# A change to a kernel

A Trainium2 kernel in raw Bass. Each change is traced through the code before it is run; then its result is given, and at the end why.

## The inputs

The reference program's inputs, by name, type and shape:

~~~text
L0_attn_x: float32 [4, 1024, 256]
L0_attn_W_kvd: float32 [256, 64]
L0_attn_b_kvd: float32 [64]
L0_attn_W_ku: float32 [64, 2048]
L0_attn_b_ku: float32 [2048]
L0_attn_W_vu: float32 [64, 2048]
L0_attn_b_vu: float32 [2048]
L0_attn_W_kr: float32 [64, 1024]
L0_attn_b_kr: float32 [1024]
L0_attn_W_qd: float32 [256, 192]
L0_attn_b_qd: float32 [192]
L0_attn_W_qu: float32 [192, 2048]
L0_attn_b_qu: float32 [2048]
L0_attn_W_qr: float32 [192, 1024]
L0_attn_b_qr: float32 [1024]
L0_attn_W_o: float32 [2048, 256]
L0_attn_b_o: float32 [256]
L0_ffn_weight: float32 [256, 256]
L0_ffn_bias: float32 [256]
~~~

## The kernel

This version passes the check below. Parts that the changes do not touch are left out, as marked.

~~~python
from contextlib import ExitStack
import numpy as np
import concourse.bass as bass
from concourse import mybir
F32 = mybir.dt.float32
F32R = mybir.dt.float32r
BF16 = mybir.dt.bfloat16
ACT = mybir.ActivationFunctionType
ALU = mybir.AluOpType
AX = mybir.AxisListType
ds = bass.ds
P = 128
NB, SEQ, HID = 4, 1024, 256
NH, HD, RD = 16, 128, 64
KVC, QC = 64, 192
NT = SEQ // P
HALF = SEQ // 2
PAIRS = NH // 2
# ... lines 19 to 21 left out
LONG_SHORT = tuple((NT - 1 - n, n) for n in range(NT // 2))
BLOCKS = len(LONG_SHORT)
# ... lines 24 to 28 left out
KEY_COLUMN = {qt: P if qt == 4 else 0 for qt in range(NT)}
assert all((long + 2) // 2 + (short + 2) // 2 == GROUPS for long, short in LONG_SHORT)
ROPE_K, QUERY_X, QUERY_Y = range(3)
PROJ_ITEMS = 3
ROPE_OPS, HI_OPS = 10, 4
LN_PIECES = 4
# ... lines 35 to 41 stand in the diff
              (6, 2, 2): (("linear", 0),), (6, 3, 2): (("linear", 1),), (7, 3, 0): (("natural", 0),), (7, 3, 2): (("natural", 1),)}
def ring_entries():
    entries = list(PROLOGUE)
    for g in range(STEPS * BLOCKS):
        m, n = divmod(g, BLOCKS)
        b, pair = divmod(m, PAIRS)
# ... lines 48 to 53 stand in the diff
    return entries
ENTRIES = ring_entries()
ITEM = {entry: i for i, entry in enumerate(ENTRIES)}
# ... lines 57 to 60 left out
WP_COLS = 2 * WQ + 2 * WK
WV_COLS = 2 * 2 * HID
B_QU, B_KU, B_VU, B_KR, B_QR, B_DOWN = 0, NH, 2 * NH, 3 * NH, 3 * NH + PAIRS, 3 * NH + 2 * PAIRS
COLUMNS = B_DOWN + 2
LOAD_HEADS = 4
# ... lines 66 to 70 left out
def build(nc, x, W_kvd, b_kvd, W_ku, b_ku, W_vu, b_vu, W_kr, b_kr, W_qd, b_qd, W_qu, b_qu, W_qr, b_qr,
          W_o, b_o, W_ffn, b_ffn, cos_t, sin_t, out):
    wp_dram = nc.dram_tensor("wp_scratch", (PAIRS, P, WP_COLS), F32R).ap()
    wv_dram = nc.dram_tensor("wv_scratch", (PAIRS, P, WV_COLS), F32R).ap()
    with ExitStack() as ctx:
        def sb(name, shape, dt=F32):
            return ctx.enter_context(nc.sbuf_tensor(name, shape, dt))
        def sem(name):
            return ctx.enter_context(nc.semaphore(name))
        ident, ident_bf, mask_bf = sb("ident", [P, P]), sb("ident_bf", [P, P], BF16), sb("mask_bf", [P, P], BF16)
        cos, sin = sb("cos", [P, SEQ]), sb("sin", [P, SEQ])
        w_down, ffn_t, bias_out = sb("w_down", [P, 2, QC + KVC]), sb("ffn_t", [P, 2, HID]), sb("bias_out", [P, HID])
        cols = sb("cols", [P, COLUMNS])
        bias_p, wc_a, c0, nat_wc = sb("bias_p", [P, PAIRS, 3]), sb("wc_a", [P, NH]), sb("c0", [P, NH]), sb("nat_wc", [P, KVC + NH])
        x_sb, xn = sb("x_sb", [P, NT, HID]), sb("xn", [P, NT, HID])
        stats, moments = sb("stats", [P, NT, 6]), sb("moments", [P, 3, NT])
        var_eps, log, rstd, newton = (sb(n, [P, NT]) for n in ("var_eps", "log", "rstd", "newton"))
        b_down = cols[:, B_DOWN:B_DOWN + 2]
        xn_t = sb("xn_t", [P, 2, SEQ])
        qa_hi, qa_lo = sb("qa_hi", [P, SEQ], F32R), sb("qa_lo", [P, SEQ], F32R)
        qb_kv_hi, qb_kv_lo = sb("qb_kv_hi", [P, SEQ], F32R), sb("qb_kv_lo", [P, SEQ], F32R)
        qb_stack = sb("qb_stack", [P, SEQ], F32R)
        kv_stack = sb("kv_stack", [P, SEQ], F32R)
        kv_nat = sb("kv_nat", [P, NT, 2 * KVC], F32R)
        c_t = [sb(f"c_t{i}", [P, NT, NH]) for i in range(2)]
# ... lines 96 to 102 stand in the diff
        q_lo = [[sb(f"q_lo0{h}", [P, SEQ], F32R) for h in range(2)]]
        k_hi = [[sb(f"k_hi0{h}", [P, SEQ], F32R) for h in range(2)]]
        k_lo = [[sb(f"k_lo0{h}", [P, SEQ], F32R) for h in range(2)]]
        swapped, k_rope, q_x, q_y = (sb(n, [P, SEQ]) for n in ("swapped", "k_rope", "q_x", "q_y"))
        row_min, row_sum, row_inv = sb("row_min", [P, 8]), sb("row_sum", [P, 4, 2, 2]), sb("row_inv", [P, 4, 2, 2])
        with ExitStack() as early:
# ... lines 109 to 119 stand in the diff
            wv_parts = [sb_early(f"wv_parts{i}", [P, 2, 2, HID], F32R) for i in range(2)]
        probs = [[sb(f"probs{i}{h}", [P, (NT + 1) * P]) for h in range(2)] for i in range(2)]
# ... lines 122 to 129 left out
        ring = [ctx.enter_context(nc.psum_tensor(f"ring{i}", [P, SEQ], F32)) for i in range(2)]
        turn = [ctx.enter_context(nc.psum_tensor(f"turn{i}", [P, 512], F32)) for i in range(2)]
# ... lines 132 to 138 stand in the diff
        norm_step, norm_log, norm_inverse, xn0_ready = sem("norm_step"), sem("norm_log"), sem("norm_inverse"), sem("xn0_ready")
        head_turned, turned_w_ready, fold_full, fold_hi, fold_lo = (
            sem(n) for n in ("head_turned", "turned_w_ready", "fold_full", "fold_hi", "fold_lo"))
        rope_scaled, rope_w_ready = sem("rope_scaled"), sem("rope_w_ready")
        parts_stored = [sem(f"parts_stored{i}") for i in range(3)]
        ffn_step, bias_step, bias_left = sem("ffn_step"), sem("bias_step"), sem("bias_left")
        ring_full = sem("ring_full")
        x_loaded = sem("x_loaded")
        stored = [sem(f"stored{n}") for n in range(BLOCKS)]
        stats_ready, combine_step, log_ready, inverse_ready, refine_step = (
            sem(n) for n in ("stats_ready", "combine_step", "log_ready", "inverse_ready", "refine_step"))
        xn_ready, residual_ready = sem("xn_ready"), sem("residual_ready")
# ... lines 151 to 157 stand in the diff
        swap_done, rope_step, hi_step, k_lo_ready = sem("swap_done"), sem("rope_step"), sem("hi_step"), sem("k_lo_ready")
        min_ready = sem("min_ready")
        exp_ready = sem("exp_ready")
        turn_full, turned_hi, turned_ready = sem("turn_full"), sem("turned_hi"), sem("turned_ready")
        u_full, u_hi_ready, u_ready, u_copied = sem("u_full"), sem("u_hi_ready"), sem("u_ready"), sem("u_copied")
        o_full, inv_ready, acc_half, acc_ready = sem("o_full"), sem("inv_ready"), sem("acc_half"), sem("acc_ready")
# ... lines 164 to 176 stand in the diff
            return ITEM[entry] % 2
        def half_tiles(k):
            return slice(k * NT // 2, (k + 1) * NT // 2)
        def natural_columns(slot):
            return ring[slot][:, 0:NT // 2 * P].rearrange("p (t c) -> p t c", c=P)
        def groups_of(g):
            return [(w, qt, kt, min(2, qt + 1 - kt)) for w, qt in enumerate(LONG_SHORT[g % BLOCKS])
                    for kt in range(0, qt + 1, 2)]
# ... lines 185 to 202 stand in the diff
                    engine.wait_ge(hi_step, m * HI_OPS + n - 5)
                to, a, b, op = (
                    (k_rope[rows, :], k_rope[rows, :], cos[rows, :], ALU.mult),
                    (swapped[rows, :], swapped[rows, :], sin[rows, :], ALU.mult),
# ... lines 207 to 215 stand in the diff
                engine.tensor_tensor(to, a, b, op).then_inc(rope_step, 1)
        def low_keys(engine, m, h):
            rows = (slice(64, P), slice(0, 64))[h]
            if m == 1 and h == 1:
                wait_stored(engine, PAIRS - 2)
                wait_stored(engine, PAIRS - 1)
            engine.wait_ge(rope_step, m * ROPE_OPS + (3 if m == 0 else 9 - 6 * h))
            engine.wait_ge(hi_step, m * HI_OPS + 2 - h)
            engine.tensor_tensor(k_lo[m % 2][h][rows, :], k_rope[rows, :], k_hi[m % 2][h][rows, :].bitcast(F32),
                                 ALU.subtract).then_inc(k_lo_ready, 1)
        @block.sync
        def _(sp):
            def swap(m, which):
                if which == 0:
                    sp.wait_ge(evacuated, m * PROJ_ITEMS + ROPE_K + 1)
                    if m > 0:
                        sp.wait_ge(rope_step, (m - 1) * ROPE_OPS + 8)
                else:
                    sp.wait_ge(evacuated, m * PROJ_ITEMS + PROJ_ITEMS)
                    sp.wait_ge(rope_step, m * ROPE_OPS + 3)
                for rows, source in ((0, k_rope if which == 0 else q_y), (64, k_rope if which == 0 else q_x)):
                    for a, b in ((rows, rows + 32), (rows + 32, rows)):
                        sp.dma_start(swapped[a:a + 32, :], source[b:b + 32, :]).then_inc(swap_done, 16)
# ... lines 239 to 245 left out
            def load_wv(m):
                if m > 1:
                    sp.wait_ge(acc_ready, (m - 1) * BLOCKS * 2)
                if m < PAIRS:
                    wait_stored(sp, m)
                sp.dma_start(wv[m % 2][:, :, :, :].rearrange("p a b c -> p (a b c)").bitcast(F32),
                             wv_dram[ds(m % PAIRS, 1)].rearrange("a p c -> p (a c)").bitcast(F32)).then_inc(wv_loaded, 16)
# ... lines 253 to 263 stand in the diff
                for keys, part in ((k_hi[slot], qb_kv_hi), (k_lo[slot], qb_kv_lo)):
                    sp.dma_start(keys[0][0:64, :].bitcast(F32), part[64:P, :].bitcast(F32)).then_inc(keys_spread[slot], 16)
                    sp.dma_start(keys[1][64:P, :].bitcast(F32), part[64:P, :].bitcast(F32)).then_inc(keys_spread[slot], 16)
# ... lines 267 to 296 left out
            def load_heads(turn):
# ... lines 298 to 331 stand in the diff
            store(NB - 1, 2)
# ... lines 333 to 336 left out
        def _(pool):
            def residual(b):
                if b > 0:
                    pool.wait_ge(xn_ready, b * LN_PIECES)
                else:
                    pool.wait_ge(xn0_ready, 2)
                    pool.wait_ge(bias_left, 1)
                for t in range(NT):
                    pool.tensor_tensor(x_sb[:, t, :], x_sb[:, t, :], bias_out[:, :], ALU.add).then_inc(residual_ready, 1)
# ... lines 346 to 361 left out
            def refine(b):
# ... lines 363 to 372 left out
                pool.tensor_tensor(shift[:, :], moments[:, 0, :], rstd[:, :], ALU.mult).then_inc(refine_step, 1)
# ... lines 374 to 381 stand in the diff
                more = b + 1 < NB
# ... lines 383 to 401 left out
            def rope_columns(p):
# ... lines 403 to 406 left out
                for part in range(2):
                    for h in range(2):
# ... lines 409 to 414 left out
                        else:
                            pool.tensor_tensor(q_to, qr[:, :, head], wq_part(to, 0)[:, h, :, other].bitcast(F32), ALU.subtract)
# ... lines 417 to 432 stand in the diff
            for rows in (slice(0, 64), slice(64, P)):
                load_rope_w(qr[rows, 1, :], W_qr[P:QC, :])
# ... lines 435 to 453 left out
            pool.wait_ge(rope_scaled, 1)
# ... lines 455 to 469 stand in the diff
        def _(act):
            def leave(what, b, k):
                entry = (what, b, k)
                act.wait_ge(ring_full, ITEM[entry] + 1)
                full = ring[slot_of(entry)][:, :]
# ... lines 475 to 481 stand in the diff
            def project_left(m, k):
                entry = ("project", m, k)
                act.wait_ge(ring_full, ITEM[entry] + 1)
                if k == ROPE_K and m > 0:
                    act.wait_ge(k_lo_ready, m * 2)
                if m == 0:
                    act.wait_ge(fold_lo, 2)
                act.activation((k_rope, q_x, q_y)[k][:, :], ring[slot_of(entry)][:, :], ACT.Identity,
                               bias=bias_p[:, ds(m % PAIRS, 1), k]).then_inc(evacuated, 1)
# ... lines 491 to 505 left out
            def next_left(what, b, k):
# ... lines 507 to 514 stand in the diff
                    down_high(b, k)
# ... lines 516 to 518 left out
            def high_keys_of(m):
                if m == 1:
                    wait_stored(act, PAIRS - 2)
                    wait_stored(act, PAIRS - 1)
                act.wait_ge(rope_step, m * ROPE_OPS + 3)
                for h, rows in ((1, slice(0, 64)), (0, slice(64, P))):
                    act.activation(k_hi[m % 2][h][rows, :], k_rope[rows, :], ACT.Identity).then_inc(hi_step, 1)
            def high_queries_of(m, h):
                act.wait_ge(rope_step, m * ROPE_OPS + 7 + h)
                act.activation(q_hi[m % 2][h][:, :], (q_x, q_y)[h][:, :], ACT.Identity).then_inc(hi_step, 1)
# ... lines 529 to 649 left out
            def head_turned_high(i):
                act.wait_ge(head_turned, i + 1)
                if i >= 2:
                    act.wait_ge(fold_full, i - 1)
                act.activation(turned[i % 2][:, 4 * P:4 * P + 1], cols[:, B_KU + i:B_KU + i + 1], ACT.Identity)
                act.activation(turned[i % 2][:, 0:4 * P], turn[i % 2][:, :], ACT.Identity).then_inc(turned_w_ready, 1)
            def folded_high(i):
                p, h = divmod(i, 2)
                act.wait_ge(fold_full, i + 1)
                if p >= 3 and h == 0:
                    wait_stored(act, p - 2)
                f, (parts, values) = fold_ps[i % 2], parts_of(p)
                folded = f[:, 0:130].rearrange("p (b c) -> p b c", b=2)[:, :, 0:64]
                act.activation(wq_part(parts, 0)[:, h, :, 64 * h:64 * h + 64], folded, ACT.Identity, scale=-SCALE)
                act.activation(values[:, h, 0, :], f[:, 256:512], ACT.Identity)
                act.activation(values[0:64, h, 1, :], f[0:64, 256:512], ACT.Identity).then_inc(fold_hi, 1)
            def first_inverse():
                act.wait_ge(norm_step, 5)
                act.activation(log[:, :], var_eps[:, :], ACT.Ln).then_inc(norm_log, 1)
                act.wait_ge(norm_log, 1)
                act.activation(rstd[:, :], log[:, :], ACT.Exp, scale=-0.5).then_inc(norm_inverse, 1)
            def first_apply():
                act.wait_ge(norm_step, NORM_STEPS)
# ... lines 673 to 707 stand in the diff
                sequence(g)
        @block.vector
        def _(dve):
            def leave(what, b, k):
# ... lines 712 to 716 left out
                elif what == "linear":
# ... lines 718 to 720 left out
                    dve.tensor_tensor(x_sb[:, some, :], ring[slot_of(entry)][:, :].rearrange("p (t n) -> p t n", n=HID), x_sb[:, some, :],
                                      ALU.add).then_inc(linear_ready, 1)
# ... lines 723 to 732 stand in the diff
                        dve.wait_ge(x_loaded, b * 16)
# ... lines 734 to 789 left out
            def sequence(g):
                b, pair, n = g // (PAIRS * BLOCKS), g // BLOCKS % PAIRS, g % BLOCKS
                if n == 0:
# ... lines 793 to 795 left out
                    minimum(g, 1)
# ... lines 797 to 802 stand in the diff
                    turned_low(g - 1, 3)
# ... lines 804 to 807 left out
                    accumulate(g - 2, 1, 1)
# ... lines 809 to 814 stand in the diff
                    accumulate(g - 2, 0, 0)
# ... lines 816 to 875 left out
            def bias_columns():
# ... lines 877 to 880 left out
                for rows, k in ((slice(64, P), QUERY_X), (slice(0, 64), QUERY_Y)):
                    dve.tensor_scalar(bias_p[rows, :, k], cols[rows, B_QR:B_QR + PAIRS], -SCALE, None, ALU.mult)
# ... lines 883 to 890 stand in the diff
                dve.tensor_tensor(mean, stats[:, :, 1], stats[:, :, 4], ALU.add)
                dve.tensor_tensor(diff, stats[:, :, 1], stats[:, :, 4], ALU.subtract)
# ... lines 893 to 942 left out
            def value_bias(load):
                dve.wait_ge(wo_loaded[load], 16)
                for h in range(load * LOAD_HEADS, (load + 1) * LOAD_HEADS):
                    bias = cols[:, B_VU + h:B_VU + h + 1]
                    if h == 0:
                        dve.tensor_scalar(bias_acc[:, :], wo[:, h, :], bias, None, ALU.mult).then_inc(bias_step, 1)
                    else:
                        dve.wait_ge(bias_step, h + 1)
                        dve.scalar_tensor_tensor(out=bias_acc[:, :], in0=wo[:, h, :], scalar=bias, in1=bias_acc[:, :], op0=ALU.mult,
                                                 op1=ALU.add).then_inc(bias_step, 1)
            def output_bias():
                dve.wait_ge(b_rows_loaded, 32)
                dve.tensor_tensor(bias_out[:, :], b_rows[:, 0, :], b_rows[:, 1, :], ALU.add).then_inc(bias_step, 1)
            def bias_leave():
                entry = ("bias", 0, 0)
                full = ring[slot_of(entry)]
                dve.wait_ge(bias_step, NH + 2)
                dve.wait_ge(ring_full, ITEM[entry] + 1)
# ... lines 961 to 999 stand in the diff
        @block.tensor
        def _(pe):
# ... lines 1002 to 1019 left out
            def begin(what, b, k):
# ... lines 1021 to 1025 left out
                if what == "transpose":
# ... lines 1027 to 1030 left out
                    for t in range(NT):
                        mm = pe.transpose(to[:, t * P:(t + 1) * P], xn[:, t, k * P:(k + 1) * P], ident[:, :])
                elif what == "down":
                    if k == 0:
# ... lines 1035 to 1044 stand in the diff
                        pe.wait_ge(bias_left, 1)
                    for t in range(NT // 2):
                        tokens = slice((k * NT // 2 + t) * P, (k * NT // 2 + t + 1) * P)
# ... lines 1048 to 1050 left out
                else:
# ... lines 1052 to 1055 left out
                    for t in range(NT // 2):
                        tokens = slice((k * NT // 2 + t) * P, (k * NT // 2 + t + 1) * P)
                        pe.matmul(to[:, t * P:t * P + KVC + NH], down_b[:, tokens], nat_wc[:, :], start=True, stop=False)
                        mm = pe.matmul(to[:, t * P + KVC:t * P + KVC + NH], down_a[:, tokens], wc_a[:, :], start=False, stop=True)
                mm.then_inc(ring_full, 1)
            def project_pair(m, k):
# ... lines 1062 to 1070 stand in the diff
                    else:
                        pe.wait_ge(wp_loaded, m * 16)
                for c in range(2):
                    tokens = slice(c * HALF, (c + 1) * HALF)
# ... lines 1075 to 1174 left out
            def sequence(g):
                b, pair, n = g // (PAIRS * BLOCKS), g // BLOCKS % PAIRS, g % BLOCKS
                if n == 0:
# ... lines 1178 to 1193 left out
                    scores(g, 2, 0)
# ... lines 1195 to 1200 stand in the diff
                    output(g - 2, 1)
# ... lines 1202 to 1204 left out
                    turn_group(g, 1, (g + 1, 0))
# ... lines 1206 to 1211 stand in the diff
                    weigh_group(g - 2, 4)
# ... lines 1213 to 1273 left out
            def turn_head(i):
                load, source = i // LOAD_HEADS, i // LOAD_HEADS % 2
                columns = slice(i % LOAD_HEADS * HD, (i % LOAD_HEADS + 1) * HD)
                to = turn[i % 2]
                if i % LOAD_HEADS == 0:
                    pe.wait_ge(turn_loaded[source], (load // 2 + 1) * (16 * TURN_DMAS))
                if i < 2:
                    pe.wait_ge(cols_ready, 1)
# ... lines 1282 to 1290 stand in the diff
                if i % LOAD_HEADS == 0:
                    pe.wait_ge(wo_loaded[i // LOAD_HEADS], 16)
# ... lines 1293 to 1299 left out
            def biases():
# ... lines 1301 to 1308 left out
                for o in range(2):
                    for k in range(2):
                        mm = pe.transpose(to[:, HALF + k * HID + o * P:HALF + k * HID + (o + 1) * P], ffn_bin[:, o, k * P:(k + 1) * P], ident[:, :])
                mm.then_inc(ring_full, 1)
            pe.wait_ge(ident_made, 2)
            pe.wait_ge(rows_loaded, 16 * ROWS_DMAS)
# ... lines 1315 to 1337 stand in the diff
                sequence(g)
# ... lines 1339 to 1345 left out
    cos, sin = np.cos(angle), np.sin(angle)
# ... lines 1347 to 1362 left out
~~~

## The check

Each version is built for the chip and then run in the instruction-level simulator with its race detector on. The run must end, and the outputs must be finite and agree with the reference within bounds. A version can fail by a data race, a semaphore race, a deadlock, NaN or inf, wrong values, a read of memory that it has not written, or a refusal by the build. The simulator fills memory that was never written with NaN and refuses most reads of bytes that still belong to an earlier tile.

## Change 1, to the kernel above

~~~diff
--- before.py
+++ after.py
@@ -35,7 +35,8 @@
 LN_TILES = NT // LN_PIECES
 COMBINE_STEPS, REFINE_STEPS = 4, 5
 PROLOGUE = (("transpose", 0, 0), ("transpose", 0, 1), ("down", 0, 0), ("down", 0, 1), ("project", 0, ROPE_K), ("project", 0, QUERY_X),
-            ("project", 0, QUERY_Y), ("bias", 0, 0), ("linear", 0, 0), ("linear", 0, 1), ("natural", 0, 0), ("natural", 0, 1))
+            ("project", 0, QUERY_Y), ("bias", 0, 0), ("natural", 0, 0), ("natural", 0, 1))
+FIRST_STEP = {(0, 3): (("linear", 0, 0),), (1, 1): (("linear", 0, 1),)}
 STEPS = NB * PAIRS
 NEXT_PAIR = {(0, 0): (ROPE_K,), (0, 3): (QUERY_X,), (1, 1): (QUERY_Y,)}
 NEXT_BATCH = {(5, 3, 0): (("transpose", 0),), (5, 3, 3): (("transpose", 1),), (6, 0, 3): (("down", 0),), (6, 1, 2): (("down", 1),),
@@ -48,6 +49,7 @@
         for x in range(SCORE_ITEMS):
             if b + 1 < NB:
                 entries += [(what, b + 1, k) for what, k in NEXT_BATCH.get((pair, n, x), ())]
+            entries += FIRST_STEP.get((g, x), ())
             if m + 1 < STEPS:
                 entries += [("project", m + 1, k) for k in NEXT_PAIR.get((n, x), ())]
             entries.append(("score", g, x))
@@ -96,7 +98,7 @@
         shift = sb("shift", [P, NT])
         xn_flat = xn[:, :, :].rearrange("p t n -> p (t n)")
         down_a, down_b = xn_flat[:, 0:SEQ], xn_flat[:, SEQ:2 * SEQ]
-        nat_full = xn_t[:, 0, 0:NT * KVC].rearrange("p (t c) -> p t c", c=KVC)
+        nat_full = down_a[:, 0:NT * KVC].rearrange("p (t c) -> p t c", c=KVC)
         wp = sb("wp", [P, WP_COLS], F32R)
         wv = [sb(f"wv{s}", [P, 2, 2, HID], F32R) for s in range(2)]
         q_hi = [[sb(f"q_hi0{h}", [P, SEQ], F32R) for h in range(2)]]
@@ -109,11 +111,12 @@
             def sb_early(name, shape, dt=F32):
                 return early.enter_context(nc.sbuf_tensor(name, shape, dt))
             wo = sb_early("wo", [P, NH, HID])
-            qu_a, qu_b, ku, vu = ([sb_early(f"{n}{i}", [rows, LOAD_HEADS * HD]) for i in range(2)]
-                                  for n, rows in (("qu_a", P), ("qu_b", 64), ("ku", 64), ("vu", 64)))
+            qu_a, qu_b, ku, vu = ([sb_early(f"{n}{i}", [P, LOAD_HEADS * HD]) for i in range(2)]
+                                  for n in ("qu_a", "qu_b", "ku", "vu"))
             turned = [sb_early(f"turned{i}", [P, 4 * P + 1]) for i in range(2)]
-            ffn, ffn_bin, alpha = sb_early("ffn", [P, 2, HID]), sb_early("ffn_bin", [P, 2, HID]), sb_early("alpha", [P, 2])
-            b_rows, bias_acc = sb_early("b_rows", [P, 2, HID]), sb_early("bias_acc", [P, HID])
+            ffn_rows, ffn_bin, alpha = sb_early("ffn_rows", [P, 2, 2, HID]), sb_early("ffn_bin", [P, 2, HID]), sb_early("alpha", [P, 2])
+            ffn, b_rows, bias_acc = ffn_rows[:, 0, :, :], ffn_rows[:, 1, :, :], sb_early("bias_acc", [P, HID])
+            first_swapped = ffn_rows[:, :, :, :].rearrange("p a b c -> p (a b c)")
             brow, ones, bprod = sb_early("brow", [P, P]), sb_early("ones", [P, P]), sb_early("bprod", [P, NH])
             qr, kr = sb_early("qr", [P, 2, NH * RD]), sb_early("kr", [P, NH * RD])
             wp_parts = [sb_early(f"wp_parts{i}", [P, WP_COLS], F32R) for i in range(2)]
@@ -132,7 +135,8 @@
         u_ps = ctx.enter_context(nc.psum_tensor("u_ps", [P, 512], F32))
         o_ps = ctx.enter_context(nc.psum_tensor("o_ps", [P, 2, HID], F32))
         ident_made = sem("ident_made")
-        x0_loaded, rows_loaded, down_loaded, turn_loaded = sem("x0_loaded"), sem("rows_loaded"), sem("down_loaded"), [sem(f"turn_loaded{i}") for i in range(2)]
+        x0_loaded = [sem(f"x0_loaded{i}") for i in range(2)]
+        rows_loaded, down_loaded, turn_loaded = sem("rows_loaded"), sem("down_loaded"), [sem(f"turn_loaded{i}") for i in range(2)]
         wo_loaded = [sem(f"wo_loaded{c}") for c in range(NH // LOAD_HEADS)]
         rope_w_loaded, ffn_loaded, b_rows_loaded, trig_loaded = sem("rope_w_loaded"), sem("ffn_loaded"), sem("b_rows_loaded"), sem("trig_loaded")
         cols_full, cols_ready = sem("cols_full"), sem("cols_ready")
@@ -151,7 +155,8 @@
         xnt_ready, down_ready, down_hi, down_lo = sem("xnt_ready"), sem("down_ready"), sem("down_hi"), sem("down_lo")
         linear_ready, c_ready = sem("linear_ready"), sem("c_ready")
         nat_left, nat_hi, nat_ready = sem("nat_left"), sem("nat_hi"), sem("nat_ready")
-        stacked = sem("stacked")
+        keys_stacked, queries_stacked = sem("keys_stacked"), sem("queries_stacked")
+        first_swap = [sem(f"first_swap{h}") for h in range(2)]
         keys_spread = [sem(f"keys_spread{s}") for s in range(2)]
         wp_loaded, wv_loaded = sem("wp_loaded"), sem("wv_loaded")
         evacuated = sem("evacuated")
@@ -164,13 +169,15 @@
         block = ctx.enter_context(nc.Block())
         SPREAD_DMAS = 4
         SWAP_DMAS = 4
-        ROWS_DMAS, TURN_DMAS, ROPE_W_DMAS = 10, 4, 5
+        ROWS_DMAS, TURN_DMAS, ROPE_W_DMAS, STACK_DMAS = 10, 7, 5, 2
         LOADS = NH // LOAD_HEADS
         fold_ps = (u_ps[:, :], o_ps[:, :, :].rearrange("p a b -> p (a b)"))
         QA, QB, VU, KU = (slice(i * P, (i + 1) * P) for i in range(4))
         KU_BKU = slice(3 * P + 64, 4 * P + 1)
         def parts_of(p):
             return (wp, wv[0]) if p == 0 else (wp_parts[(p - 1) % 2], wv_parts[(p - 1) % 2])
+        def down_part(k):
+            return ((down_b, qb_kv_hi, qb_kv_lo, 1), (down_a, qa_hi, qa_lo, 0))[k]
         def wait_stored(engine, p):
             engine.wait_ge(parts_stored[0 if p == 0 else 1 + (p - 1) % 2], 32 * (1 if p == 0 else (p - 1) // 2 + 1))
         def slot_of(entry):
@@ -185,18 +192,23 @@
         def probs_of(g, w, h):
             long, short = LONG_SHORT[g % BLOCKS]
             return probs[g % 2][h][:, (long + 1) * P * w:][:, 0:((long, short)[w] + 1) * P]
+        def swaps_done(m, which):
+            return 16 * SWAP_DMAS * (2 * m + which)
         def rope(engine, m, steps):
             slot = m % 2
             x_rows, y_rows, rows = slice(64, P), slice(0, 64), slice(0, P)
+            other = swapped if m > 0 else first_swapped
             for n in steps:
                 if not (m == 0 and n == 0):
                     engine.wait_ge(rope_step, m * ROPE_OPS + n)
                 if n == 0:
                     if m == 0:
                         engine.wait_ge(trig_loaded, 32)
-                    engine.wait_ge(swap_done, m * (32 * SWAP_DMAS) + 16 * SWAP_DMAS)
-                if n == 3:
-                    engine.wait_ge(swap_done, m * (32 * SWAP_DMAS) + 32 * SWAP_DMAS)
+                    engine.wait_ge(swap_done, swaps_done(m, 0) if m > 0 else 16 * SWAP_DMAS)
+                if n == 3 and m > 0:
+                    engine.wait_ge(swap_done, swaps_done(m, 1))
+                if n in (3, 4) and m == 0:
+                    engine.wait_ge(first_swap[n - 3], 32)
                 if m > 0 and n in (3, 9):
                     engine.wait_ge(k_lo_ready, m * 2 + (1 if n == 3 else 2))
                 if n >= 8:
@@ -207,9 +219,9 @@
                     (k_rope[rows, :], k_rope[rows, :], swapped[rows, :], ALU.add),
                     (q_x[x_rows, :], q_x[x_rows, :], cos[x_rows, :], ALU.mult),
                     (q_y[y_rows, :], q_y[y_rows, :], cos[y_rows, :], ALU.mult),
-                    (swapped[rows, :], swapped[rows, :], sin[rows, :], ALU.mult),
-                    (q_x[x_rows, :], q_x[x_rows, :], swapped[x_rows, :], ALU.add),
-                    (q_y[y_rows, :], q_y[y_rows, :], swapped[y_rows, :], ALU.add),
+                    (other[rows, :], other[rows, :], sin[rows, :], ALU.mult),
+                    (q_x[x_rows, :], q_x[x_rows, :], other[x_rows, :], ALU.add),
+                    (q_y[y_rows, :], q_y[y_rows, :], other[y_rows, :], ALU.add),
                     (q_lo[slot][0][rows, :], q_x[rows, :], q_hi[slot][0][:, :].bitcast(F32), ALU.subtract),
                     (q_lo[slot][1][rows, :], q_y[rows, :], q_hi[slot][1][:, :].bitcast(F32), ALU.subtract),
                 )[n]
@@ -253,11 +265,18 @@
             def load_x(b):
                 sp.wait_ge(acc_ready, ((b - 1) * PAIRS + 1) * BLOCKS * 2)
                 sp.dma_start(x_sb[:, :, :], x[ds(b, 1)].rearrange("a (t p) d -> p (a t) d", p=P)).then_inc(x_loaded, 16)
+            def first_swaps():
+                sp.wait_ge(ffn_step, 6)
+                sp.wait_ge(bias_step, NH + 2)
+                for h, (rows, source) in enumerate(((64, q_x), (0, q_y))):
+                    sp.wait_ge(evacuated, QUERY_X + h + 1)
+                    for a, b in ((rows, rows + 32), (rows + 32, rows)):
+                        sp.dma_start(first_swapped[a:a + 32, :], source[b:b + 32, :]).then_inc(first_swap[h], 16)
             def stack(b):
-                sp.wait_ge(down_lo, b * 2 + 2)
-                for rows, part in ((slice(0, 64), qb_kv_hi), (slice(64, P), qb_kv_lo)):
-                    sp.dma_start(kv_stack[rows, :].bitcast(F32), part[64:P, :].bitcast(F32)).then_inc(stacked, 16)
-                    sp.dma_start(qb_stack[rows, :].bitcast(F32), part[0:64, :].bitcast(F32)).then_inc(stacked, 16)
+                sp.wait_ge(down_lo, b * 2 + 1)
+                for to, source, signal in ((kv_stack, slice(64, P), keys_stacked), (qb_stack, slice(0, 64), queries_stacked)):
+                    for rows, part in ((slice(0, 64), qb_kv_hi), (slice(64, P), qb_kv_lo)):
+                        sp.dma_start(to[rows, :].bitcast(F32), part[source, :].bitcast(F32)).then_inc(signal, 16)
             def spread_keys(slot, blocks_done=None):
                 if blocks_done is not None:
                     sp.wait_ge(min_ready, blocks_done * SCORE_ITEMS)
@@ -298,34 +317,41 @@
                 if turn >= 2:
                     sp.wait_ge(head_turned, (turn - 1) * LOAD_HEADS)
                 heads = slice(turn * LOAD_HEADS * HD, (turn + 1) * LOAD_HEADS * HD)
-                for to, source in ((qu_a, W_qu[0:P, heads]), (qu_b, W_qu[P:QC, heads]), (ku, W_ku[:, heads]), (vu, W_vu[:, heads])):
-                    sp.dma_start(to[turn % 2][:, :], source).then_inc(turn_loaded[turn % 2], 16)
-            def load_row(to, source):
-                sp.dma_start(to, source).then_inc(rows_loaded, 16)
-            sp.dma_start(x_sb[:, :, :], x[0].rearrange("(t p) d -> p t d", p=P)).then_inc(x0_loaded, 16)
-            for first, bias in ((B_QU, b_qu), (B_KU, b_ku), (B_VU, b_vu)):
-                load_row(brow[first:first + NH, :], bias.rearrange("(h p) -> h p", p=P))
-            for first, bias in ((B_KR, b_kr), (B_QR, b_qr)):
-                by_head = bias.rearrange("(p h d) -> h p d", h=2, d=RD)
-                load_row(brow[first:first + PAIRS, 0:64], by_head[1])
-                load_row(brow[first:first + PAIRS, 64:P], by_head[0])
-            as_row = lambda bias: bias.rearrange("(a p) -> a p", a=1)
-            load_row(brow[B_DOWN:B_DOWN + 1, :], as_row(b_qd[0:P]))
-            load_row(brow[B_DOWN + 1:B_DOWN + 2, 0:64], as_row(b_qd[P:QC]))
-            load_row(brow[B_DOWN + 1:B_DOWN + 2, 64:P], as_row(b_kvd))
+                sp.dma_start(qu_a[turn % 2][:, :], W_qu[0:P, heads]).then_inc(turn_loaded[turn % 2], 16)
+                for to, source in ((qu_b, W_qu[P:QC, heads]), (vu, W_vu[:, heads]), (ku, W_ku[:, heads])):
+                    for rows in (slice(0, 64), slice(64, P)):
+                        sp.dma_start(to[turn % 2][rows, :], source).then_inc(turn_loaded[turn % 2], 16)
+            def store_parts(p):
+                sp.wait_ge(rope_w_ready, p * 2 + 2)
+                sp.wait_ge(fold_lo, p * 2 + 2)
+                parts, values = parts_of(p)
+                stored_p = parts_stored[0 if p == 0 else 1 + (p - 1) % 2]
+                sp.dma_start(wp_dram[p].bitcast(F32), parts[:, :].bitcast(F32)).then_inc(stored_p, 16)
+                sp.dma_start(wv_dram[p].bitcast(F32), values[:, :, :, :].rearrange("p a b c -> p (a b c)").bitcast(F32)).then_inc(stored_p, 16)
+            def load_wo(c):
+                sp.dma_start(wo[:, c * LOAD_HEADS:(c + 1) * LOAD_HEADS, :],
+                             W_o[c * LOAD_HEADS * P:(c + 1) * LOAD_HEADS * P, :].rearrange("(h p) n -> p h n", p=P)).then_inc(wo_loaded[c], 16)
+            x_tiles = x[0].rearrange("(t p) d -> p t d", p=P)
+            sp.dma_start(x_sb[:, 0:NT // 2, :], x_tiles[:, 0:NT // 2, :]).then_inc(x0_loaded[0], 16)
+            sp.dma_start(x_sb[:, NT // 2:NT, :], x_tiles[:, NT // 2:NT, :]).then_inc(x0_loaded[1], 16)
             load_heads(0)
             sp.dma_start(w_down[:, :, 0:QC], W_qd.rearrange("(c p) n -> p c n", p=P)).then_inc(down_loaded, 16)
             sp.dma_start(w_down[:, :, QC:QC + KVC], W_kvd.rearrange("(c p) n -> p c n", p=P)).then_inc(down_loaded, 16)
             load_heads(1)
-            for c in (2, 3):
-                sp.dma_start(wo[:, c * LOAD_HEADS:(c + 1) * LOAD_HEADS, :],
-                             W_o[c * LOAD_HEADS * P:(c + 1) * LOAD_HEADS * P, :].rearrange("(h p) n -> p h n", p=P)).then_inc(wo_loaded[c], 16)
+            load_wo(2)
+            load_wo(3)
             load_heads(2)
+            store_parts(0)
+            store_parts(1)
+            stack(0)
+            store_parts(2)
             load_heads(3)
-            stack(0)
             swap(0, 0)
+            store_parts(3)
             spread_keys(0)
-            swap(0, 1)
+            first_swaps()
+            for p in range(4, PAIRS):
+                store_parts(p)
             load_wp(1)
             for m in range(STEPS):
                 step(m)
@@ -374,8 +400,8 @@
                 pool.wait_ge(refine_step, done + 5)
             def down_low(b, k):
                 pool.wait_ge(down_hi, b * 2 + k + 1)
-                pool.tensor_tensor((qa_lo, qb_kv_lo)[k][:, :], (down_a, down_b)[k], (qa_hi, qb_kv_hi)[k][:, :].bitcast(F32),
-                                   ALU.subtract).then_inc(down_lo, 1)
+                full, high, low, _ = down_part(k)
+                pool.tensor_tensor(low[:, :], full, high[:, :].bitcast(F32), ALU.subtract).then_inc(down_lo, 1)
                 pool.wait_ge(down_lo, b * 2 + k + 1)
             def step(m):
                 b, pair = divmod(m, PAIRS)
@@ -417,16 +443,12 @@
                             last = pool.tensor_tensor(k_to, kr[:, head], wk_part(to, 0)[:, other].bitcast(F32), ALU.subtract)
                     last.then_inc(rope_w_ready, 1)
                     pool.wait_ge(rope_w_ready, done + part + 1)
-            def store_parts(p):
-                pool.wait_ge(fold_lo, p * 2 + 2)
-                parts, values = parts_of(p)
-                stored_p = parts_stored[0 if p == 0 else 1 + (p - 1) % 2]
-                pool.dma_start(wp_dram[p].bitcast(F32), parts[:, :].bitcast(F32)).then_inc(stored_p, 16)
-                pool.dma_start(wv_dram[p].bitcast(F32), values[:, :, :, :].rearrange("p a b c -> p (a b c)").bitcast(F32)).then_inc(stored_p, 16)
             pool.memset(ident[:, :], 0.0).then_inc(ident_made, 1)
             pool.wait_ge(ident_made, 1)
             pool.affine_select(out=ident[:, :], in_=ident[:, :], compare_op=ALU.not_equal, fill=1.0, base=0,
                                pattern=[[-1, P]], channel_multiplier=1).then_inc(ident_made, 1)
+            pool.dma_start(wo[:, 0:LOAD_HEADS, :], W_o[0:LOAD_HEADS * P, :].rearrange("(h p) n -> p h n", p=P)).then_inc(wo_loaded[0], 16)
+            pool.wait_ge(x0_loaded[1], 16)
             def load_rope_w(to, source):
                 pool.dma_start(to, source).then_inc(rope_w_loaded, 16)
             load_rope_w(qr[:, 0, :], W_qr[0:P, :])
@@ -455,15 +477,10 @@
             rope_columns(0)
             rope_columns(1)
             rope_columns(2)
-            store_parts(0)
-            store_parts(1)
             for p in range(3, PAIRS):
                 rope_columns(p)
-                store_parts(p - 1)
-                if p == 5:
-                    residual(0)
-                    pool.wait_ge(residual_ready, NT)
-            store_parts(PAIRS - 1)
+            residual(0)
+            pool.wait_ge(residual_ready, NT)
             for m in range(STEPS):
                 step(m)
         @block.scalar
@@ -475,7 +492,8 @@
                 if what == "transpose":
                     act.activation(xn_t[:, k, :], full, ACT.Identity).then_inc(xnt_ready, 1)
                 elif what == "down":
-                    act.activation((down_a, down_b)[k], full, ACT.Identity, bias=b_down[:, k:k + 1]).then_inc(down_ready, 1)
+                    to, _, _, part = down_part(k)
+                    act.activation(to, full, ACT.Identity, bias=b_down[:, part:part + 1]).then_inc(down_ready, 1)
                 elif what == "natural":
                     act.wait_ge(c_ready, b * 2 + k + 1)
                     act.activation(nat_full[:, half_tiles(k), :], natural_columns(slot_of(entry))[:, :, 0:KVC], ACT.Identity).then_inc(nat_left, 1)
@@ -507,8 +525,14 @@
                 if b < NB:
                     leave(what, b, k)
             def down_high(b, k):
+                full, high, _, _ = down_part(k)
                 act.wait_ge(down_ready, b * 2 + k + 1)
-                act.activation((qa_hi, qb_kv_hi)[k][:, :], (down_a, down_b)[k], ACT.Identity).then_inc(down_hi, 1)
+                act.activation(high[:, :], full, ACT.Identity).then_inc(down_hi, 1)
+            def first_down_high(k):
+                _, high, _, part = down_part(k)
+                entry = ("down", 0, k)
+                act.wait_ge(ring_full, ITEM[entry] + 1)
+                act.activation(high[:, :], ring[slot_of(entry)][:, :], ACT.Identity, bias=b_down[:, part:part + 1]).then_inc(down_hi, 1)
             def next_down_high(b, k):
                 if b < NB:
                     act.wait_ge(ring_full, ITEM["project", b * PAIRS - 1, QUERY_Y] + 1)
@@ -673,35 +697,66 @@
                 for t in range(NT // 2, NT):
                     last = act.activation(xn[:, t, :], x_sb[:, t, :], ACT.Identity, scale=rstd[:, t:t + 1], bias=shift[:, t:t + 1])
                 last.then_inc(xn0_ready, 1)
+            def load_row(to, source):
+                act.dma_start(to, source).then_inc(rows_loaded, 16)
             act.preload_act_table_set("natural_log_exp_and_others")
-            for c in range(2):
-                act.dma_start(wo[:, c * LOAD_HEADS:(c + 1) * LOAD_HEADS, :],
-                              W_o[c * LOAD_HEADS * P:(c + 1) * LOAD_HEADS * P, :].rearrange("(h p) n -> p h n", p=P)).then_inc(wo_loaded[c], 16)
+            for first, bias in ((B_QU, b_qu), (B_KU, b_ku), (B_VU, b_vu)):
+                load_row(brow[first:first + NH, :], bias.rearrange("(h p) -> h p", p=P))
+            for first, bias in ((B_KR, b_kr), (B_QR, b_qr)):
+                by_head = bias.rearrange("(p h d) -> h p d", h=2, d=RD)
+                load_row(brow[first:first + PAIRS, 0:64], by_head[1])
+                load_row(brow[first:first + PAIRS, 64:P], by_head[0])
+            as_row = lambda bias: bias.rearrange("(a p) -> a p", a=1)
+            load_row(brow[B_DOWN:B_DOWN + 1, :], as_row(b_qd[0:P]))
+            load_row(brow[B_DOWN + 1:B_DOWN + 2, 0:64], as_row(b_qd[P:QC]))
+            load_row(brow[B_DOWN + 1:B_DOWN + 2, 64:P], as_row(b_kvd))
+            act.dma_start(wo[:, LOAD_HEADS:2 * LOAD_HEADS, :],
+                          W_o[LOAD_HEADS * P:2 * LOAD_HEADS * P, :].rearrange("(h p) n -> p h n", p=P)).then_inc(wo_loaded[1], 16)
+            first_inverse()
             act.wait_ge(cols_ready, 1)
             head_turned_high(0)
             head_turned_high(1)
-            first_inverse()
-            for i in range(NH):
-                folded_high(i)
-                if i + 2 < NH:
-                    head_turned_high(i + 2)
-                if i == 0:
-                    first_apply()
-                elif i == 1:
-                    leave("transpose", 0, 0)
-                    leave("transpose", 0, 1)
-                elif i == 2:
-                    for k in range(2):
-                        leave("down", 0, k)
-                        down_high(0, k)
-                elif i == 5:
-                    for k in (ROPE_K, QUERY_X, QUERY_Y):
-                        project_left(0, k)
-                elif i == 7:
-                    high_keys_of(0)
-                elif i == 10:
-                    high_queries_of(0, 0)
-                    high_queries_of(0, 1)
+            folded_high(0)
+            head_turned_high(2)
+            first_apply()
+            folded_high(1)
+            head_turned_high(3)
+            folded_high(2)
+            head_turned_high(4)
+            leave("transpose", 0, 0)
+            folded_high(3)
+            leave("transpose", 0, 1)
+            head_turned_high(5)
+            folded_high(4)
+            head_turned_high(6)
+            first_down_high(0)
+            folded_high(5)
+            folded_high(6)
+            head_turned_high(7)
+            first_down_high(1)
+            head_turned_high(8)
+            folded_high(7)
+            project_left(0, ROPE_K)
+            head_turned_high(9)
+            folded_high(8)
+            head_turned_high(10)
+            project_left(0, QUERY_X)
+            project_left(0, QUERY_Y)
+            folded_high(9)
+            head_turned_high(11)
+            folded_high(10)
+            head_turned_high(12)
+            folded_high(11)
+            head_turned_high(13)
+            high_keys_of(0)
+            folded_high(12)
+            head_turned_high(14)
+            folded_high(13)
+            high_queries_of(0, 0)
+            head_turned_high(15)
+            folded_high(14)
+            folded_high(15)
+            high_queries_of(0, 1)
             leave("natural", 0, 0)
             leave("natural", 0, 1)
             for g in range(STEPS * BLOCKS + DRAIN):
@@ -723,10 +778,14 @@
             def next_left(what, b, k):
                 if b < NB:
                     leave(what, b, k)
-            def first_down_low(k):
+            def first_down(k):
+                full, high, low, part = down_part(k)
+                entry = ("down", 0, k)
+                dve.wait_ge(ring_full, ITEM[entry] + 1)
+                dve.tensor_scalar(full, ring[slot_of(entry)][:, :], b_down[:, part:part + 1], None, ALU.add).then_inc(down_ready, 1)
+                dve.wait_ge(down_ready, k + 1)
                 dve.wait_ge(down_hi, k + 1)
-                dve.tensor_tensor((qa_lo, qb_kv_lo)[k][:, :], (down_a, down_b)[k], (qa_hi, qb_kv_hi)[k][:, :].bitcast(F32),
-                                  ALU.subtract).then_inc(down_lo, 1)
+                dve.tensor_tensor(low[:, :], full, high[:, :].bitcast(F32), ALU.subtract).then_inc(down_lo, 1)
             def next_statistics(b, piece):
                 if b < NB:
                     if piece == 0:
@@ -797,6 +856,8 @@
                     if pair == 3:
                         next_statistics(b + 1, 2)
                     minimum(g, 2)
+                    if g == 0:
+                        leave("linear", 0, 0)
                     accumulate(g - 2, 0, 1)
                     u_low(g - 1, 0)
                     invert_sums(g - 1)
@@ -809,6 +870,8 @@
                     invert_sums(g)
                 elif n == 1:
                     minimum(g, 0)
+                    if g == 1:
+                        leave("linear", 0, 1)
                     if pair == 3:
                         next_statistics(b + 1, 3)
                     turned_low(g - 1, 1)
@@ -883,8 +946,9 @@
                 dve.tensor_tensor(bprod[:, :], cols[:, B_QU:B_QU + NH], cols[:, B_KU:B_KU + NH], ALU.mult).then_inc(bias_step, 1)
             def first_moments():
                 mean, diff, squares = (moments[:, i, :] for i in range(3))
-                dve.wait_ge(x0_loaded, 16)
                 for t in range(NT):
+                    if t % (NT // 2) == 0:
+                        dve.wait_ge(x0_loaded[t // (NT // 2)], 16)
                     last = dve.bn_stats(stats[:, t, :], x_sb[:, t, :])
                 last.then_inc(norm_step, 1)
                 dve.wait_ge(norm_step, 1)
@@ -961,39 +1025,46 @@
                 dve.tensor_tensor(bias_out[:, :], full[:, 0:HID], bias_out[:, :], ALU.add)
                 dve.tensor_scalar(c0[:, :], full[:, HID:HID + NH], SCALE, None, ALU.mult)
                 dve.tensor_copy(ffn_t[:, :, :].rearrange("p a c -> p (a c)"), full[:, HALF:SEQ]).then_inc(bias_left, 1)
+            first_moments()
             bias_columns()
-            first_moments()
             first_refine()
             dve.wait_ge(ident_made, 8)
-            for i in range(NH):
-                folded_low(i)
-                if i == 2:
-                    first_down_low(0)
-                    first_down_low(1)
-                elif i == 3:
-                    binary_ffn()
-                    value_bias(0)
-                elif i == 4:
-                    value_bias(1)
-                    value_bias(2)
-                elif i == 5:
-                    rope(dve, 0, range(0, 3))
-                elif i == 6:
-                    value_bias(3)
-                    output_bias()
-                elif i == 7:
-                    low_keys(dve, 0, 1)
-                    low_keys(dve, 0, 0)
-                elif i == 8:
-                    rope(dve, 0, range(3, 8))
-                elif i == 9:
-                    bias_leave()
-                elif i == 11:
-                    rope(dve, 0, range(8, ROPE_OPS))
-                elif i >= 14:
-                    leave("linear", 0, i - 14)
-            dve.wait_ge(bias_left, 1)
+            folded_low(0)
+            value_bias(0)
+            folded_low(1)
+            folded_low(2)
+            value_bias(1)
+            folded_low(3)
+            binary_ffn()
+            folded_low(4)
+            value_bias(2)
+            first_down(0)
+            folded_low(5)
+            folded_low(6)
+            first_down(1)
+            value_bias(3)
+            output_bias()
+            rope(dve, 0, range(0, 1))
+            folded_low(7)
+            folded_low(8)
+            rope(dve, 0, range(1, 3))
+            rope(dve, 0, range(3, 4))
+            folded_low(9)
+            bias_leave()
+            rope(dve, 0, range(4, 5))
+            folded_low(10)
+            folded_low(11)
+            rope(dve, 0, range(5, 7))
+            folded_low(12)
+            folded_low(13)
+            rope(dve, 0, range(7, 8))
+            rope(dve, 0, range(8, 9))
+            folded_low(14)
+            folded_low(15)
+            low_keys(dve, 0, 1)
+            low_keys(dve, 0, 0)
             leave("natural", 0, 0)
+            rope(dve, 0, range(9, ROPE_OPS))
             leave("natural", 0, 1)
             for g in range(STEPS * BLOCKS + DRAIN):
                 sequence(g)
@@ -1035,10 +1106,11 @@
                         pe.wait_ge(xnt_ready, b * 2 + 2)
                     if b == 0 and k == 0:
                         pe.wait_ge(down_loaded, 32)
+                    part = down_part(k)[3]
                     for half in range(2):
                         tokens = slice(half * HALF, (half + 1) * HALF)
                         for kc in range(2):
-                            mm = pe.matmul(to[:, tokens], w_down[:, kc, k * P:(k + 1) * P], xn_t[:, kc, tokens],
+                            mm = pe.matmul(to[:, tokens], w_down[:, kc, part * P:(part + 1) * P], xn_t[:, kc, tokens],
                                            start=(kc == 0), stop=(kc == 1))
                 elif what == "linear":
                     if b == 0 and k == 0:
@@ -1062,9 +1134,12 @@
                 entry = ("project", m, k)
                 slot_left(entry)
                 to = ring[slot_of(entry)]
+                if m % PAIRS == 0 and k == QUERY_X:
+                    pe.wait_ge(queries_stacked, (m // PAIRS + 1) * (16 * STACK_DMAS))
+                    pe.wait_ge(down_lo, (m // PAIRS + 1) * 2)
                 if k == 0:
                     if m % PAIRS == 0:
-                        pe.wait_ge(stacked, (m // PAIRS + 1) * (16 * SPREAD_DMAS))
+                        pe.wait_ge(keys_stacked, (m // PAIRS + 1) * (16 * STACK_DMAS))
                     if m == 0:
                         pe.wait_ge(fold_lo, 2)
                         pe.wait_ge(rope_w_ready, 2)
@@ -1195,6 +1270,8 @@
                     scores(g, 2, 1)
                     turn_group(g - 1, 4)
                     weigh_group(g - 1, 2)
+                    if g == 0:
+                        begin("linear", 0, 0)
                     if pair == 6:
                         begin("down", b + 1, 0)
                     project(g, QUERY_X)
@@ -1206,6 +1283,8 @@
                 elif n == 1:
                     scores(g, 0, 0)
                     scores(g, 0, 1)
+                    if g == 1:
+                        begin("linear", 0, 1)
                     project(g, QUERY_Y)
                     output(g - 2, 0)
                     turn_group(g - 1, 2, (g, 1))
@@ -1282,9 +1361,8 @@
                 else:
                     pe.wait_ge(turned_w_ready, i - 1)
                 pe.transpose(to[:, QA], qu_a[source][:, columns], ident[:, :])
-                for half in range(2):
-                    for where, raw in ((QB, qu_b), (VU, vu), (KU, ku)):
-                        mm = pe.transpose(to[:, where][:, half * 64:half * 64 + 64], raw[source][:, columns], ident[0:64, 0:64])
+                for where, raw in ((QB, qu_b), (VU, vu), (KU, ku)):
+                    mm = pe.transpose(to[:, where], raw[source][:, columns], ident[:, :])
                 mm.then_inc(head_turned, 1)
             def fold(i):
                 pe.wait_ge(turned_w_ready, i + 1)
@@ -1315,23 +1393,44 @@
             pe.transpose(turn[0][:, 0:COLUMNS], brow[0:COLUMNS, :], ident[0:COLUMNS, 0:COLUMNS]).then_inc(cols_full, 1)
             turn_head(0)
             turn_head(1)
-            for i in range(NH):
-                fold(i)
-                if i + 2 < NH:
-                    turn_head(i + 2)
-                if i == 1:
-                    begin("transpose", 0, 0)
-                    begin("transpose", 0, 1)
-                elif i == 2:
-                    begin("down", 0, 0)
-                    begin("down", 0, 1)
-                elif i == 5:
-                    for k in (ROPE_K, QUERY_X, QUERY_Y):
-                        project_pair(0, k)
-                elif i == 8:
-                    biases()
-                elif i in (12, 13):
-                    begin("linear", 0, i - 12)
+            fold(0)
+            turn_head(2)
+            fold(1)
+            turn_head(3)
+            fold(2)
+            turn_head(4)
+            turn_head(5)
+            begin("transpose", 0, 0)
+            fold(3)
+            begin("transpose", 0, 1)
+            fold(4)
+            turn_head(6)
+            begin("down", 0, 0)
+            fold(5)
+            turn_head(7)
+            fold(6)
+            begin("down", 0, 1)
+            fold(7)
+            turn_head(8)
+            turn_head(9)
+            project_pair(0, ROPE_K)
+            fold(8)
+            turn_head(10)
+            project_pair(0, QUERY_X)
+            project_pair(0, QUERY_Y)
+            fold(9)
+            turn_head(11)
+            biases()
+            fold(10)
+            turn_head(12)
+            fold(11)
+            turn_head(13)
+            fold(12)
+            turn_head(14)
+            fold(13)
+            turn_head(15)
+            fold(14)
+            fold(15)
             begin("natural", 0, 0)
             begin("natural", 0, 1)
             for g in range(STEPS * BLOCKS + DRAIN):
~~~

### Trace

1. The hunks, in order.
 - PROLOGUE loses both "linear" items. FIRST_STEP puts them into the ring at (0,3) and (1,1).
 - `nat_full` moves from `xn_t` to `down_a`.
 - `qu_b`, `ku`, `vu` become 128 rows. `ffn` and `b_rows` become halves of `ffn_rows`, aliased as `first_swapped`.
 - `x0_loaded` becomes two semaphores. `stacked` splits into `keys_stacked` and `queries_stacked`. `first_swap` is new. TURN_DMAS is 7, STACK_DMAS 2.
 - `down_part` makes item 0 the qb/kv half and item 1 the qa half.
 - `rope` uses `first_swapped` for m = 0, with new counts.
 - SP gains `first_swaps`, `store_parts` and split head loads. Pool loses its stores, and `residual(0)` moves to the end.
 - ACT issues the bias rows, gets `first_down_high`, and has an explicit prologue order.
 - DVE gets `first_down`, loses `wait_ge(bias_left, 1)`, and is reordered.
 - PE is reordered, projects behind split waits, and uses full transposes.

2. Ring order. Entries are T0 T1 D0 D1 PK PX PY bias N0 N1 (0 to 9). PE issues T0, T1, D0, D1, PK, PX, PY, `biases()`, N0, N1: the same order. At g=0 the list puts linear 0 before project QUERY_X and score 3; PE has `scores(g, 2, 1)`, `begin("linear", 0, 0)`, `project(g, QUERY_X)`. At g=1, linear 1 follows score 0 and precedes QUERY_Y, as on PE. Parity agrees.

3. `nat_full` on `down_a`. It takes 8*64 = 512 columns. ACT writes columns 0:256 after natural 0 and 256:512 after natural 1. Natural 1 reads `down_a` tokens 512:1024, and natural 0's reads of 0:512 end before its `ring_full`. Could the subtraction that reads `down_a` still run? PE's PX waits `down_lo` for both items before natural is issued, at b=0 and, through blocks 0 and 1 of pair 7, for later batches. Closed. Linear can now read `xn_t` later without finding `nat_full` there.

4. Head loads. One qu_a DMA plus three tensors by two halves is 7, matching TURN_DMAS; turn_head(8) needs 2*112 = 224. Both halves hold the same 64 rows, so one 128-column transpose gives the two copies made before. Both partition halves are written before the read. The reservation does not grow, since a 64-row tensor already takes its bytes on every partition.

5. Swap counts. For m=0 only swap(0,0) posts, 64. At m=1, which=0 the total is 128 and `swaps_done(1,0)` is 128; which=1 gives 192. At m=31 it is 64*62 = 3968, equal to 64 + 30*128 + 64. Good.

6. `first_swapped` aliases `ffn` and `b_rows`. `sp.wait_ge(bias_step, NH + 2)` counts bprod (1), value_bias (16), output_bias (1) = 18, so b_rows has been read. `ffn_step` 6 rests on binary_ffn, whose lines are left out. Rope 3 waits `first_swap[0]` 32 and rope 4 `first_swap[1]` 32, two DMAs each, so no q_x or q_y is overwritten while it is copied. Rope 5 to 7 follow in chain.

7. Deadlock walk. SP: store 0 (fold_lo 2), store 1 (4), stack(0) (down_lo 1), store 2 (6), load_heads(3) (head_turned 8), swap (evacuated 1), store 3 (8), first_swaps (evacuated 3, bias_step 18), stores 4 to 7. ACT's folded_high(8) needs store 2: DVE does first_down(0) after folded_low(4), then folded_low(5). folded_high(10) needs store 3: project_left K precedes folded_high(8), so swap(0,0) can run and rope 0 releases folded_low(7). folded_high(12) needs store 4: both query evacuations precede folded_high(9). folded_high(14) needs store 5: folded_low(11) follows bias_leave, whose biases follow fold(9) and turn_head(11). On PE, turn_head(5) needs turned_w_ready 4, from head_turned_high(3), before T0. Rope 8 needs hi_step 3, given by high_queries 0 after folded_high(13); rope 9 needs 4. No cycle in the printed waits.

8. Removed `dve.wait_ge(bias_left, 1)`. It stood before natural's reads of `c0`. Could DVE read c0 stale? After bias_leave, rope 4 is issued on the same strict FIFO, and rope 5 waits rope_step 5, a completion of a later DVE instruction. That closes it, and N1's slot also sits behind the bias entry.

9. Stack after `down_lo` b*2+1. Item 0 is now qb_kv, so the sources are complete. qb_stack's previous reader, QUERY_Y of the last pair, is waited for in `next_down_high`. PK waits keys_stacked 32; PX waits queries_stacked 32 and down_lo 2.

10. `first_down_high` beside `first_down`. ACT: `act.wait_ge(ring_full, ITEM[entry] + 1)`, then `act.activation(high[:, :], ring[slot_of(entry)][:, :], ...)`. DVE: `dve.wait_ge(ring_full, ITEM[entry] + 1)`, then `dve.tensor_scalar(full, ring[slot_of(entry)][:, :], ...)`. For k=0 both wait ring_full 3 and read all of ring0 (two banks, all quadrants); for k=1 both wait 4 and read ring1. Does anything order the two reads? DVE's `wait_ge(down_hi, k + 1)` stands after its PSUM read, before the subtraction. ACT does not wait down_ready. ACT's preceding head_turned_high(6) and DVE's preceding value_bias(2) do not tie either read to the other. So the pair is unordered.

11. Is such a pair harmful? The Trainium skill, on its PSUM page, says that two engines on one bank and quadrant at once raise a collision, ScalarE read with VectorE read included, and that readers mostly get wrong data. Before the change only ACT left "down" from PSUM, and its high part was taken from SBUF. The unchanged natural path has ACT `wait_ge(c_ready, ...)` before reading a bank that DVE also drains, so those two reads are ordered.

12. Reuse of those slots by PE. PK on ring0 waits keys_stacked, which follows down_lo 1, which follows down_hi 1; PX waits down_lo 2. ACT's read is therefore finished before either overwrite. Only the read against the read is left open.

13. Weighing. Schedule, counts, aliases and slot reuse close on the printed lines. The open place is step 10: two engines released by one ring_full value onto the same banks, met in the prologue, with overlap likely whenever both are idle. The forecast is a PSUM bank conflict; the doubt is whether the detector counts two reads. The unseen ffn_step count is a lesser risk.

Verdict before the run: it fails with a data race (chance of passing: 42 in 100).

### Result

The version failed with a data race.

~~~text
PsumBankConflict: PSUM bank conflict (core 0): DVE READ(ring0) and the earlier Activation READ(ring0) both use PSUM bank 0, partitions 0-31, and nothing orders them: the earlier instruction is Activation instruction #49 and engine DVE is only synchronized with Activation instructions through #46.
Prior Instruction I-2091 : ACT Activation wait:S[ring_full]>=3 out=[dt.float32r@qb_kv_hi_set:[[1024, 128], [1, 1024]]] in=[dt.float32@ring0_set:[[1024, 128], [1, 1024]], dt.float32@cols_set+65:[[66, 128], [1, 1]], 1, 0] func=ActivationFunctionType.Identity  update:S[down_hi]++1
Current Instruction I-6197 : DVE TensorScalarPtr wait:S[ring_full]>=3 out=[dt.float32@xn_set+1024:[[2048, 128], [1, 1024]]] in=[dt.float32@ring0_set:[[1024, 128], [1, 1024]], dt.float32@cols_set+65:[[66, 128], [1, 1]]] op0=AluOpType.add reverse0=False op1=AluOpType.bypass reverse1=False apply_transpose=False is_tensor_scalar_addr=False is_scalar_tensor_tensor=False is_tensor_tensor_scan=False negate_second_output=False  update:S[down_ready]++1
~~~

## Trying a fix

Step 10 found it. The current instruction I-6197 is the DVE `dve.tensor_scalar` of `first_down(0)`, the prior I-2091 (Activation #49) is `first_down_high(0)`; both wait ring_full 3. DVE is synchronized only through Activation #46. `first_down(1)` has the same slip.

~~~diff
--- before.py
+++ after.py
@@ -783,7 +783,7 @@
                 entry = ("down", 0, k)
                 dve.wait_ge(ring_full, ITEM[entry] + 1)
+                dve.wait_ge(down_hi, k + 1)
                 dve.tensor_scalar(full, ring[slot_of(entry)][:, :], b_down[:, part:part + 1], None, ALU.add).then_inc(down_ready, 1)
                 dve.wait_ge(down_ready, k + 1)
-                dve.wait_ge(down_hi, k + 1)
                 dve.tensor_tensor(low[:, :], full, high[:, :].bitcast(F32), ALU.subtract).then_inc(down_lo, 1)
             def next_statistics(b, piece):
~~~

`down_hi` is posted by the ACT read itself, so waiting for k + 1 before the DVE read orders both pairs, k = 0 and k = 1. The later subtraction stays covered. DVE already had this wait in the same function and ACT needs nothing from between, so no cycle is added. PE reuse still follows `down_lo`. The remaining risk is a second fault in the left-out lines, hidden until now. Chance of passing: 82 in 100.

The patched version passed the check.

The patched version passed, so moving `dve.wait_ge(down_hi, k + 1)` ahead of the `tensor_scalar` cures both pairs in the simulator; it was not run on a chip. It adds no more order than the bank needs. It gives up the overlap of DVE's full copy with ACT's rounding read; the split itself stays. Making ACT wait for `down_ready` before its read would be another place.

## Why change 1 failed

The message reports two reads of one bank and quadrant that nothing orders. The Trainium skill's PSUM page gives the harm: two engines on one bank and quadrant at once raise `PSUM_COLLISION`, ScalarE read with VectorE read included, and colliding readers mostly get wrong data. Before the change ACT alone read the ring for "down", and `first_down_low` subtracted SBUF operands. A chip would be harmed whenever the two reads overlap, which nothing prevented (not run).

The trace in hindsight. Step 10 decided it, and step 11 supplied the rule. The result settles step 13's doubt, "whether the detector counts two reads": it does.

Step 6 left the `ffn_step` count to unprinted lines, and step 11 took the natural path's DVE drain from lines not printed. The simulator stopped at k=0, so the message does not show the like pair at k=1 on ring1. The pass of the patched version bears out that the printed order closes with the wait moved, and no second fault showed.

To carry over. When ScalarE and VectorE both read the same PSUM bank and quadrant, check that the waits, direct or through other instructions, put one engine's read after the completion of the other's; a wait that stands only before later arithmetic does not order the two reads. Reads of different banks or quadrants need no such order.
